# A change to a kernel

A Trainium2 kernel in raw Bass. Each change is traced through the code before it is run; then its result is given, and at the end why.

## The inputs

The reference program's inputs, by name, type and shape:

~~~text
x: float32 [32, 256, 320]
ctx_2048: float32 [32, 120, 512]
fside_S_0: float32 [256]
L0_xattn_W_q: float32 [320, 320]
L0_xattn_W_k: float32 [512, 320]
L0_xattn_W_v: float32 [512, 320]
L0_xattn_W_k_ip: float32 [512, 320]
L0_xattn_W_v_ip: float32 [512, 320]
L0_xattn_W_out: float32 [320, 320]
L0_xattn_b_out: float32 [320]
~~~

## The kernel

This version passes the check below. Parts that the changes do not touch are left out, as marked.

~~~python
import concourse.bass as bass
from concourse import mybir
from contextlib import ExitStack
B, S, C = 32, 256, 320
T_ALL, E = 120, 512
N_IP = 4
T = T_ALL - N_IP
H = 20
DH = C // H
SCALE = DH ** -0.5
SEM_SCALE = 0.5
EPS = 1e-12
P = 128
QB = S // P
KC, KE = 3, E // P
ROWS = [P, P, C - 2 * P]
PAIRS = H // 2
QUAD = 2 * DH
HU = 4
UNITS = H // HU * QB
ALL = B * UNITS
ZW = N_IP + 2 + DH
BLK = ZW + T + ZW
YW = ZW + T
CP = KC * P
KQ = 4
Q01, K_ROWS, K_TRANSPOSED, Q2 = range(KQ)
BACK = 5
PARTS = 3
COPIES = PARTS * P // QUAD
NORM_HEADS = ((0, 12), (12, H))
NORMS = len(NORM_HEADS)
def cross_attention(nc, x, xt01, xt2, ctxt, ipt, mask, wq, wk, wv, wki, wvi, wo, bo,
                    ident_c, headmask_c, ipmask_c, out):
    f32, f32r = mybir.dt.float32, mybir.dt.float32r
    ALU = mybir.AluOpType
    ACT = mybir.ActivationFunctionType
    AX = mybir.AxisListType.X
    ctx = ExitStack()
    with ctx:
        def sb(name, shape, dt=f32):
            return ctx.enter_context(nc.sbuf_tensor(name, shape, dt))
        def ps(name, shape):
            return ctx.enter_context(nc.psum_tensor(name, shape, f32))
        def sem(name):
            return ctx.enter_context(nc.semaphore(name))
        Wq = sb("Wq", [P, KC, CP])
        Wqhi, Wqlo = sb("Wqhi", [P, KC, CP], f32r), sb("Wqlo", [P, KC, CP], f32r)
        Wohi, Wolo = sb("Wohi", [P, KC, C], f32r), sb("Wolo", [P, KC, C], f32r)
        Wkhi, Wklo = sb("Wkhi", [P, KE, C], f32r), sb("Wklo", [P, KE, C], f32r)
        vchi, vclo = sb("vchi", [P, KE, C + P], f32r), sb("vclo", [P, KE, C + P], f32r)
        chi, clo = vchi[:, :, C:C + P], vclo[:, :, C:C + P]
        ident, ones = sb("ident", [P, P]), sb("ones", [P, P])
        headmask = sb("headmask", [P, 2])
        ipmask = sb("ipmask", [H * N_IP, C])
        smask = sb("smask", [P, QB])
        expo = sb("expo", [P, 1])
        ipinv = sb("ipinv", [P, B * N_IP])
        ipnorm = sb("ipnorm", [P, 1])
        kipT = sb("kipT", [P, KC, B * N_IP])
        kiphi = sb("kiphi", [P, KC, B * N_IP], f32r)
        kiplo = sb("kiplo", [P, KC, B * N_IP], f32r)
        kdiphi = sb("kdiphi", [P, KC, 2, B * N_IP], f32r)
        kdiplo = sb("kdiplo", [P, KC, 2, B * N_IP], f32r)
# ... lines 65 to 71 left out
        qhi = [sb(f"qhi{i}", [P, KC, S], f32r) for i in range(2)]
        qlo = [sb(f"qlo{i}", [P, KC, S], f32r) for i in range(2)]
# ... lines 74 to 76 left out
        kdhi, kdlo = sb("kdhi", [P, KC, 2, T_ALL], f32r), sb("kdlo", [P, KC, 2, T_ALL], f32r)
        qs = [sb(f"qs{i}", [P, PAIRS, S], f32r) for i in range(2)]
        ks = [sb(f"ks{i}", [P, PAIRS, 2 * T_ALL], f32r) for i in range(2)]
# ... lines 80 to 96 left out
        on = [on_both[:, i] for i in range(2)]
# ... lines 98 to 101 left out
        def early(buffer, k, n):
            flat = buffer[:].rearrange("p a b -> p (a b)" if len(buffer.shape) == 3 else
                                       "p a b c -> p (a b c)")
            return flat[:, 0:k * n].rearrange("p (k n) -> p k n", k=k)
# ... lines 106 to 113 left out
        vip_dram = nc.dram_tensor("vip_scratch", (B, N_IP, C), f32, kind="Internal").ap()
        wq_in, wk_in, ip_in, wvo_in = sem("wq_in"), sem("wk_in"), sem("ip_in"), sem("wvo_in")
        consts_in, vip_out = sem("consts_in"), sem("vip_out")
# ... lines 117 to 119 left out
        qs_in = [sem(f"qs_in{i}") for i in range(2)]
        ks_in = [sem(f"ks_in{i}") for i in range(2)]
        stored = [sem(f"stored{i}") for i in range(2)]
        w_high, w_split, stacks_cleared = sem("w_high"), sem("w_split"), sem("stacks_cleared")
        ip_power, ip_diag, ip_spread_mm = sem("ip_power"), sem("ip_diag"), sem("ip_spread_mm")
        preset, expo_set, ip_squared = sem("preset"), sem("expo_set"), sem("ip_squared")
        ip_norm_mm, ip_k_mm, ip_v_mm = sem("ip_norm_mm"), sem("ip_k_mm"), sem("ip_v_mm")
        kip_split, kdip_ready = sem("kip_split"), sem("kdip_ready")
        ip_floor, ip_inv, kip_ready, vip_ready = (sem("ip_floor"), sem("ip_inv"), sem("kip_ready"),
                                                  sem("vip_ready"))
        scores_mm, max_done, exp_done = sem("scores_mm"), sem("max_done"), sem("exp_done")
# ... lines 131 to 135 left out
        k_low, kd_ready, vbd_ready = sem("k_low"), sem("kd_ready"), sem("vbd_ready")
        q_low, g_spread = sem("q_low"), sem("g_spread")
        split_hi, x_split, context_split, oT_done = (sem("split_hi"), sem("x_split"),
                                                     sem("context_split"), sem("oT_done"))
# ... lines 140 to 147 left out
        N_CONSTS = 16 * 4
        def wait(eng, s, n):
            if not isinstance(n, int) or n > 0:
                eng.wait_ge(s, n)
        def is_unit(b, u):
            return not isinstance(b, int) or 0 <= UNITS * b + u < ALL
        def is_batch(b):
            return not isinstance(b, int) or 0 <= b < B
        def every_batch(eng, batch):
            for b in range(-2, B + 2):
                batch(b, b % 2, b // 2)
        def parts_in(s, pair):
            return s, 16 * COPIES * (pair + 1)
        def slot(u):
            u %= UNITS
            return slice(u % QB * H + u // QB * HU, u % QB * H + u // QB * HU + HU)
        def some_heads(t, part):
            h0, h1 = NORM_HEADS[part]
            pattern = "p (q h) z -> p q h z" if len(t.shape) == 3 else "p (q h) -> p q h"
            return t[:].rearrange(pattern, q=QB)[:, :, h0:h1]
        @block.sync
        def _(sp):
            def load_wq():
                sp.dma_start(Wq[:, 0:2, 0:C], wq[0:2 * P, :].rearrange("(k p) n -> p k n", p=P)).then_inc(
                    wq_in, 16)
                for half in range(2):
                    sp.dma_start(Wq[ROWS[2] * half:ROWS[2] * (half + 1), 2, 0:C], wq[2 * P:C, :]).then_inc(
                        wq_in, 16)
            def load_other_weights():
                for dst, src, s in ((Wk, wk, wk_in), (ipT, ipt, ip_in), (Wki, wki, ip_in), (Wvi, wvi, ip_in),
                                    (Wv, wv, wvo_in)):
                    src = src if dst is ipT else src.rearrange("(k p) n -> p k n", p=P)
                    sp.dma_start(dst[:], src).then_inc(s, 16)
                sp.dma_start(Wo[:, 0:2, :], wo[0:2 * P, :].rearrange("(k p) n -> p k n", p=P)).then_inc(
                    wvo_in, 16)
                sp.dma_start(Wo[0:ROWS[2], 2, :], wo[2 * P:C, :]).then_inc(wvo_in, 16)
                sp.dma_start(Wo[ROWS[2]:ROWS[2] + 1, 2, :], bo).then_inc(wvo_in, 16)
            def load_batch(b, par):
                sp.dma_start(xT[par][:, 0:2, :], xt01[b]).then_inc(batch_in[par], 16)
                for half in range(2):
                    sp.dma_start(xT[par][ROWS[2] * half:ROWS[2] * (half + 1), 2, :], xt2[b]).then_inc(
                        batch_in[par], 16)
                sp.dma_start(cT[par][:], ctxt[b]).then_inc(batch_in[par], 16)
            def copy_parts(stack, hi, lo, parts, s):
                for r in range(P // QUAD):
                    n = len(range(r, PAIRS, P // QUAD))
                    for i, part in enumerate(parts):
                        src = (hi, lo)[part][QUAD * r:QUAD * (r + 1), 0:n]
                        if len(src.shape) == 4:
                            src = src.rearrange("p m e t -> p m (e t)")
                        sp.dma_start(stack[QUAD * i:QUAD * (i + 1), r:PAIRS:P // QUAD, :].bitcast(f32),
                                     src.bitcast(f32)).then_inc(s, 16)
            load_wq()
            load_batch(0, 0)
            load_other_weights()
            def batch(b, par, pair):
                if is_batch(b + 3):
                    wait(sp, context_split, b + 2)
                    load_batch(b + 3, 1 - par)
                if isinstance(b, int) and b == -1:
                    sp.wait_ge(vip_ready, 1)
                    sp.dma_start(vip_dram.rearrange("b n c -> (b n) c"), vip[:]).then_inc(vip_out, 16)
                    sp.wait_ge(vip_out, 16)
                if is_batch(b):
                    wait(sp, vbd_ready, b - 1)
                    sp.dma_start(viprep[par][:], vip_dram[b].unsqueeze(0).broadcast_to(
                        [H, N_IP, C])).then_inc(vip_in[par], 16)
                    wait(sp, back_free, BACK * (b - 1))
                    sp.dma_start(xn[par][:], x[b].rearrange("(q p) c -> p q c", p=P)).then_inc(
                        xn_in[par], 16)
                if is_batch(b - 2):
                    wait(sp, back_free, BACK * (b - 1))
                    sp.dma_start(out[b - 2].rearrange("(q p) c -> p q c", p=P), y[par][:]).then_inc(
                        stored[par], 16)
                if is_batch(b + 2):
                    sp.wait_ge(kd_ready, b + 3)
                    copy_parts(ks[par], kdhi, kdlo, (0, 1, 0), ks_in[par])
                    sp.wait_ge(q_low, 2 * (b + 3))
                    copy_parts(qs[par], qhi[par], qlo[par], (0, 0, 1), qs_in[par])
            every_batch(sp, batch)
            for par in range(2):
                sp.wait_ge(stored[par], 16 * (B // 2))
        @block.tensor
        def _(pe):
            mm, tr = nc.tensor.matmul, nc.tensor.transpose
            pe.wait_ge(preset, 1)
            pe.wait_ge(w_split, 2)
            def image_prompt():
                pe.wait_ge(ip_in, 16 * 3)
                for m in range(KC):
                    for k in range(KE):
                        last = mm(yP[0][0:ROWS[m], 0, m * P:(m + 1) * P], Wki[:, k, m * P:m * P + ROWS[m]],
                                  ipT[:, k, :], start=k == 0, stop=k == KE - 1)
                last.then_inc(ip_k_mm, 1)
                pe.wait_ge(ip_squared, 1)
                for k in range(KE):
                    last = mm(transP[:, 0:1], ipT2[:, k, :], ones[:, 0:1], start=k == 0, stop=k == KE - 1)
                last.then_inc(ip_norm_mm, 1)
                for k in range(KE):
                    last = mm(scoresP[0][:, 0:C], ipT[:, k, :], Wvi[:, k, :], start=k == 0, stop=k == KE - 1)
                last.then_inc(ip_v_mm, 1)
                pe.wait_ge(ip_diag, 1)
                mm(scoresP[1][:, 0:P], ones[:], diag[:, 0, :], start=True, stop=True).then_inc(ip_spread_mm, 1)
            def units_may_start():
                pe.wait_ge(kip_ready, 1)
                pe.wait_ge(vip_ready, 1)
                pe.wait_ge(ip_inv, 1)
                pe.wait_ge(w_split, 4)
            def products_of(dst, operands):
                for n, (stationary, moving) in enumerate(operands):
                    last = mm(dst, stationary, moving, start=n == 0, stop=n == len(operands) - 1)
                return last
            def kq(b, par, pair, piece):
                if not is_batch(b):
                    return
                if piece == Q01:
                    wait(pe, vg_free, b)
                wait(pe, kq_free, KQ * b + piece)
                if piece != K_TRANSPOSED:
                    pe.wait_ge(context_split if piece == K_ROWS else x_split, b + 1)
                if piece in (Q01, Q2):
                    for m in (0, 1) if piece == Q01 else (2,):
                        cols = slice(m * P, (m + 1) * P)
                        last = products_of(sharedP[:, m % 2 * S:m % 2 * S + S], [
                            (w[:, k, cols], x_[:, k, :]) for k in range(KC - 1)
                            for w, x_ in ((Wqhi, xhi), (Wqlo, xhi), (Wqhi, xlo))] + [
                            (Wqhi[:, KC - 1, cols], x_[:, KC - 1, :]) for x_ in (xhi, xlo)])
                elif piece == K_ROWS:
                    if isinstance(b, int) and b == 0:
                        pe.wait_ge(w_split, 3)
                    last = products_of(sharedP[:, 0:C], [
                        (c[:, k, :], w[:, k, :]) for k in range(KE)
                        for c, w in ((chi, Wkhi), (chi, Wklo), (clo, Wkhi))])
                else:
                    for m in range(KC):
                        last = tr(sharedP[0:ROWS[m], m * T:(m + 1) * T], k_rows[:, m * P:m * P + ROWS[m]],
                                  ident[0:T, 0:T])
                last.then_inc(kq_mm, 1)
            def vg(b, par, pair, piece):
                if not is_batch(b):
                    return
                if isinstance(b, int) and b < 3:
                    pe.wait_ge(kq_free, KQ * (b + 1))
                else:
                    pe.wait_ge(back_free, BACK * (b - 2))
                products_of(sharedP[:, 0:C + P], [
                    (c[:, k, :], w[:, k, :]) for k in range(KE)
                    for c, w in ((chi, vchi), (chi, vclo), (clo, vchi))]).then_inc(vg_mm, 1)
            def back(b, par, pair, piece):
                if not is_batch(b):
                    return
                if piece == 0:
                    if isinstance(b, int):
                        pe.wait_ge(vg_free, min(b + 3, B))
                        pe.wait_ge(kq_free, KQ * min(b + 4, B))
                    else:
                        pe.wait_ge(kq_free, KQ * (b + 4))
                    pe.wait_ge(pip_done, b + 1)
                wait(pe, back_free, BACK * b + piece)
# ... lines 307 to 330 left out
            def scores(b, par, pair, u):
                if not is_unit(b, u):
                    return
                g, q = u // QB, u % QB
                if u == 0:
                    pe.wait_ge(*parts_in(qs_in[par], pair))
                    pe.wait_ge(*parts_in(ks_in[par], pair))
                    if isinstance(b, int) and b == 0:
                        pe.wait_ge(stacks_cleared, 1)
                wait(pe, exp_done, UNITS * b + u - 1)
                for j in range(2):
                    last = mm(scoresP[u % 2][:, 2 * T_ALL * j:2 * T_ALL * (j + 1)],
                              qs[par][:, 2 * g + j, q * P:(q + 1) * P], ks[par][:, 2 * g + j, :],
                              start=True, stop=True)
                last.then_inc(scores_mm, 1)
            def transposes(b, par, u):
                if not is_unit(b, u):
                    return
                pe.wait_ge(exp_done, UNITS * b + u + 1)
                wait(pe, probT_ready, UNITS * b + u)
                for h in range(HU):
                    last = tr(transP[0:T, h * P:(h + 1) * P], prob[:, (2 * par + u) % 4, h, :], ident[:])
                last.then_inc(trans_mm, 1)
            def products(b, par, u):
                if not is_unit(b, u):
                    return
                if u == 0:
                    pe.wait_ge(g_spread, b + 1)
                pe.wait_ge(probT_ready, UNITS * b + u + 1)
                wait(pe, zlo_done, UNITS * b + u - 1)
                for h in range(HU):
                    r = h % 2
                    last = mm(yP[u % 2][:, h // 2, r * YW:(r + 1) * YW], probT[:, u % 2, h, :],
                              rhs[par][:, u // QB * 2 + h // 2, r * ZW:r * ZW + YW], start=True, stop=True)
                last.then_inc(y_mm, 1)
            SHARED = [(back, -2, 2), (back, -2, 3), (back, -2, 4), (vg, 1, 0), (kq, 2, Q01),
                      (kq, 2, K_ROWS), (kq, 2, K_TRANSPOSED), (kq, 2, Q2), (back, -1, 0), (back, -1, 1)]
            def batch(b, par, pair):
                for u in range(UNITS):
                    what, off, piece = SHARED[u]
                    what(b + off, (par + off) % 2, pair + (par + off) // 2, piece)
                    if u == 4 and isinstance(b, int) and b == -2:
                        image_prompt()
                    if u == 0 and isinstance(b, int) and b == -1:
                        units_may_start()
                    if u + 2 < UNITS:
                        scores(b, par, pair, u + 2)
                    else:
                        scores(b + 1, 1 - par, pair + par, u + 2 - UNITS)
                    transposes(b, par, u)
                    if u:
                        products(b, par, u - 1)
                    else:
                        products(b - 1, 1 - par, UNITS - 1)
            every_batch(pe, batch)
        @block.scalar
        def _(act):
            copy = nc.scalar.copy
            act.dma_start(ident[:], ident_c).then_inc(consts_in, 16)
            act.dma_start(headmask[:], headmask_c).then_inc(consts_in, 16)
            act.dma_start(ipmask[:], ipmask_c).then_inc(consts_in, 16)
            act.dma_start(smask[:], mask).then_inc(consts_in, 16)
            act.wait_ge(preset, 1)
            act.wait_ge(wq_in, 16 * 3)
            nc.scalar.mul(Wqhi[:], Wq[:], SCALE).then_inc(w_high, 1)
            def wk_high():
                act.wait_ge(wk_in, 16)
                copy(Wkhi[:], Wk[:]).then_inc(w_high, 1)
            def wv_wo_high():
                act.wait_ge(wvo_in, 16 * 4)
                copy(vchi[:, :, 0:C], Wv[:]).then_inc(w_high, 1)
                copy(Wohi[:, 0:2, :], Wo[:, 0:2, :])
                copy(Wohi[0:ROWS[2] + 1, 2, :], Wo[0:ROWS[2] + 1, 2, :]).then_inc(w_high, 1)
            def image_prompt():
                act.wait_ge(ip_k_mm, 1)
                copy(kipT[:, 0:2, :], yP[0][:, 0, 0:2 * P].rearrange("p (m n) -> p m n", m=2))
                copy(kipT[0:ROWS[2], 2, :], yP[0][0:ROWS[2], 0, 2 * P:3 * P]).then_inc(kip_ready, 1)
                act.wait_ge(ip_v_mm, 1)
                copy(vip[:], scoresP[0][:, 0:C]).then_inc(vip_ready, 1)
                act.wait_ge(ip_spread_mm, 1)
                copy(ipinv[:], scoresP[1][:, 0:P]).then_inc(ip_inv, 1)
            def kq(b, par, pair, piece):
                if not is_batch(b):
                    return
                act.wait_ge(kq_mm, KQ * b + piece + 1)
                if piece == Q01:
                    if not isinstance(b, int) or b > 1:
                        act.wait_ge(*parts_in(qs_in[par], pair - 1))
                    q = sharedP[:, 0:2 * S].rearrange("p (m s) -> p m s", m=2)
                    copy(qhi[par][:, 0:2, :], q)
                    copy(qlo[par][:, 0:2, :].bitcast(f32), q).then_inc(kq_free, 1)
                elif piece == Q2:
                    copy(qhi[par][0:ROWS[2], 2, :], sharedP[0:ROWS[2], 0:S])
                    copy(qlo[par][0:ROWS[2], 2, :].bitcast(f32), sharedP[0:ROWS[2], 0:S]).then_inc(kq_free, 1)
                elif piece == K_ROWS:
                    wait(act, kd_ready, b)
                    copy(k_rows, sharedP[0:T, 0:C]).then_inc(kq_free, 1)
                else:
                    for r, m0, m1 in ((P, 0, 2), (ROWS[2], 2, 3)):
                        k = sharedP[0:r, m0 * T:m1 * T].rearrange("p (m t) -> p m t", t=T)
                        copy(khi[0:r, m0:m1], k)
                        last = copy(klo[0:r, m0:m1].bitcast(f32), k)
                    last.then_inc(kq_free, 1)
            def vg(b, par, pair, piece):
                if not is_batch(b):
                    return
                act.wait_ge(vg_mm, b + 1)
                wait(act, y_mm, UNITS * (b - 1))
                copy(rhs[par][:, 0, ZW:YW], sharedP[0:T, C:C + T])
                copy(ip_products[:], sharedP[0:T, C + T:C + T_ALL])
                for r in range(2):
                    at = r * YW + ZW - DH
                    last = copy(rhs[par][:, :, at:at + DH],
                                sharedP[0:T, 0:C].rearrange("p (j r d) -> p r j d", r=2, d=DH)[:, r])
                last.then_inc(vg_free, 1)
            def back(b, par, pair, piece):
                if not is_batch(b):
                    return
                if piece < 3:
                    act.wait_ge(back_mm, BACK * b + piece + 1)
                if piece == 0:
                    copy(pipT[:], sharedP[0:H * N_IP, 0:S]).then_inc(back_free, 1)
                elif piece == 1:
                    copy(oThi[:, 0:2, :], sharedP[:, 0:2 * S].rearrange("p (m s) -> p m s", m=2)
                         ).then_inc(oT_done, 1)
                elif piece == 2:
                    copy(oThi[0:ROWS[2], 2, :], sharedP[0:ROWS[2], 0:S]).then_inc(oT_done, 1)
            def split(b, par, pair, piece):
                if not is_batch(b):
                    return
                if piece == 0:
                    act.wait_ge(batch_in[par], 64 * (pair + 1))
                    wait(act, kq_mm, KQ * b)
                    copy(xhi[:], xT[par][:]).then_inc(split_hi, 1)
                else:
                    wait(act, vg_mm, b)
                    copy(vchi[:, :, C:C + T_ALL], cT[par][:]).then_inc(split_hi, 1)
            def evac_trans(b, par, u):
                if not is_unit(b, u):
                    return
                act.wait_ge(trans_mm, UNITS * b + u + 1)
                wait(act, y_mm, UNITS * b + u - 1)
                copy(probT[:, u % 2, :, :], transP[0:T, :].rearrange("t (h s) -> t h s", h=HU)
                     ).then_inc(probT_ready, 1)
            def exp_unit(b, par, u):
                if not is_unit(b, u):
                    return
                act.wait_ge(max_done, UNITS * b + u + 1)
                wait(act, yp_done, UNITS * b + u - 3)
                if u == 0:
                    wait(act, fused_done, b - 1)
                sc = scoresP[u % 2][:, 0:HU * T_ALL].rearrange("p (h t) -> p h t", h=HU)
                copy(sip[par][:, slot(u), :], sc[:, :, T:T_ALL])
                for h in range(HU):
                    last = nc.scalar.activation(prob[:, (2 * par + u) % 4, h, :], sc[:, h, 0:T], ACT.Exp,
                                                bias=negmax[:, u % 2, h:h + 1])
                last.then_inc(exp_done, 1)
            BANK_FIRST = (0, 8, 9)
            SHARED = [(back, -2, 2), (back, -2, 3), (back, -2, 4), (vg, 1, 0), (kq, 2, Q01),
                      (kq, 2, K_ROWS), (kq, 2, K_TRANSPOSED), (kq, 2, Q2), (back, -1, 0), (back, -1, 1)]
            def batch(b, par, pair):
                for u in range(UNITS):
                    what, off, piece = SHARED[u]
                    if u in BANK_FIRST:
                        what(b + off, (par + off) % 2, pair + (par + off) // 2, piece)
                    if u + 1 < UNITS:
                        exp_unit(b, par, u + 1)
                    else:
                        exp_unit(b + 1, 1 - par, 0)
                    if u not in BANK_FIRST:
                        what(b + off, (par + off) % 2, pair + (par + off) // 2, piece)
                    evac_trans(b, par, u)
                    if u == 4 and is_batch(b - 1):
                        act.wait_ge(fsh_done, b)
                        wait(act, pip_done, b - 1)
                        nc.scalar.activation(fexp[:], fsh[:], ACT.Exp).then_inc(fexp_done, 1)
                    if u in (1, 3):
                        split(b + 2, par, pair + 1, u // 3)
                    if isinstance(b, int) and b == -2:
                        if u == 1:
                            wk_high()
                        if u == 4:
                            image_prompt()
                            wv_wo_high()
            every_batch(act, batch)
        @block.vector
        def _(dve):
            v = nc.vector
            v.memset(ones[:], 1.0)
            v.memset(Wq[:, :, C:CP], 0.0)
            for t in (khi, klo, kipT):
                v.memset(t[ROWS[2]:, 2, :].bitcast(f32), 0.0)
            for t in (vchi, vclo):
                v.memset(t[:, :, C + T_ALL:].bitcast(f32), 0.0)
            for i in range(2):
                for r in range(2):
                    v.memset(rhs[i][:, :, r * YW + N_IP:r * YW + N_IP + 1], 1.0)
                    v.memset(rhs[i][:, :, r * YW + N_IP + 1:r * YW + N_IP + 2], 0.0)
            v.memset(oTlo[ROWS[2]:ROWS[2] + 1, 2, :].bitcast(f32), 0.0)
            v.memset(oThi[ROWS[2]:ROWS[2] + 1, 2, :].bitcast(f32), 1.0).then_inc(preset, 1)
            dve.wait_ge(w_high, 1)
            v.scalar_tensor_tensor(Wqlo[:], Wq[:], SCALE, Wqhi[:].bitcast(f32), ALU.mult,
                                   ALU.subtract).then_inc(w_split, 1)
            dve.wait_ge(w_split, 1)
            low_rows = slice(ROWS[2], P)
            v.tensor_copy(Wqhi[low_rows, 2, :], Wqlo[low_rows, 2, :].bitcast(f32)).then_inc(w_split, 1)
            def one_off_work():
                dve.wait_ge(w_high, 2)
                v.tensor_tensor(Wklo[:], Wk[:], Wkhi[:].bitcast(f32), ALU.subtract).then_inc(w_split, 1)
                dve.wait_ge(ip_in, 16 * 3)
                v.tensor_tensor(ipT2[:], ipT[:], ipT[:], ALU.mult).then_inc(ip_squared, 1)
                dve.wait_ge(ip_norm_mm, 1)
                v.tensor_scalar(ipnorm[:], transP[:, 0:1], EPS * EPS, 1.0 / SEM_SCALE ** 2,
                                ALU.max, ALU.mult).then_inc(ip_floor, 1)
                dve.wait_ge(kip_ready, 1)
                v.tensor_copy(kiphi[:], kipT[:]).then_inc(kip_split, 1)
                dve.wait_ge(kip_split, 1)
                v.tensor_tensor(kiplo[:], kipT[:], kiphi[:].bitcast(f32), ALU.subtract).then_inc(kip_split, 1)
                dve.wait_ge(ip_power, 1)
                dve.wait_ge(consts_in, N_CONSTS)
                v.tensor_scalar(diag[:, 0, :], ident[:], ipnorm[:], None, ALU.mult).then_inc(ip_diag, 1)
                dve.wait_ge(w_high, 4)
                v.tensor_tensor(vclo[:, :, 0:C], Wv[:], vchi[:, :, 0:C].bitcast(f32), ALU.subtract)
                v.tensor_tensor(Wolo[:, 0:2, :], Wo[:, 0:2, :], Wohi[:, 0:2, :].bitcast(f32), ALU.subtract)
                last_rows = slice(0, ROWS[2] + 1)
                v.tensor_tensor(Wolo[last_rows, 2, :], Wo[last_rows, 2, :], Wohi[last_rows, 2, :].bitcast(f32),
                                ALU.subtract).then_inc(w_split, 1)
            def clear_stacks():
                for i in range(2):
                    v.memset(qs[i][PARTS * QUAD:, :, :].bitcast(f32), 0.0)
                    last = v.memset(ks[i][PARTS * QUAD:, :, :].bitcast(f32), 0.0)
                last.then_inc(stacks_cleared, 1)
            def evac_zlo(b, par, u):
                if not is_unit(b, u):
                    return
                if u == 0:
                    wait(dve, on_done, b - 1)
                z = yP[u % 2][:, :, 0:2 * (YW + T)].rearrange("p k (r x) -> p k r x", r=2)[:, :, :, 0:ZW]
                last = v.tensor_copy(zlo[par][:, slot(u), :].rearrange("p (k r) z -> p k r z", r=2), z)
                last.then_inc(zlo_done, 1)
            def row_max(b, par, u):
                if not is_unit(b, u):
                    return
                sc = scoresP[u % 2][:, 0:HU * T_ALL].rearrange("p (h t) -> p h t", h=HU)
                dve.wait_ge(scores_mm, UNITS * b + u + 1)
                wait(dve, exp_done, UNITS * b + u - 1)
                v.tensor_reduce(negmax[:, u % 2, :], sc[:, :, 0:T], AX, ALU.max, negate=True
                                ).then_inc(max_done, 1)
# ... lines 579 to 608 left out
            def split_x(b, par):
                if not is_batch(b):
                    return
                dve.wait_ge(split_hi, 2 * b + 1)
                v.tensor_tensor(xlo[:], xT[par][:], xhi[:].bitcast(f32), ALU.subtract).then_inc(x_split, 1)
            def norms(b, par, part):
                if not is_batch(b):
                    return
                dve.wait_ge(zlo_done, UNITS * b + NORM_HEADS[part][1] // HU * QB)
                l = some_heads(zlo[par], part)[:, :, :, N_IP]
                v.scalar_tensor_tensor(some_heads(floor2, part), l, EPS * EPS, l, ALU.mult,
                                       ALU.mult).then_inc(floor_done, 1)
                wait(dve, on_done, b)
                v.reciprocal(some_heads(rl, part), l).then_inc(rl_done, 1)
                dve.wait_ge(floor_done, NORMS * b + part + 1)
                wait(dve, rnorm_done, NORMS * b)
                v.tensor_tensor(some_heads(norm2c, part), some_heads(norm2[par], part),
                                some_heads(floor2, part), ALU.max).then_inc(norm2c_done, 1)
            def per_head(t):
                return t[:].unsqueeze(2).broadcast_to([P, QB * H, N_IP])
            def ip_scores(b, par):
                if not is_batch(b):
                    return
                dve.wait_ge(rnorm_done, NORMS * (b + 1))
                v.tensor_tensor(cosn[:], zlo[par][:, :, 0:N_IP], per_head(rnorm), ALU.mult).then_inc(cos_done, 1)
                dve.wait_ge(cos_done, b + 1)
                dve.wait_ge(exp_done, UNITS * (b + 1))
# ... lines 636 to 641 left out
            def ip_probs(b, par):
# ... lines 643 to 649 left out
                v.tensor_tensor(fscale[:].rearrange("p (q h) -> p q h", q=QB),
                                frec[:].rearrange("p (q h) -> p q h", q=QB),
                                smask[:].unsqueeze(2).broadcast_to([P, QB, H]), ALU.mult).then_inc(fscale_done, 1)
                dve.wait_ge(fscale_done, b + 1)
                wait(dve, back_mm, BACK * (b - 1))
                v.tensor_tensor(pip[par][:].rearrange("p q (h n) -> p (q h) n", n=N_IP), fexp[:],
                                per_head(fscale), ALU.mult).then_inc(pip_done, 1)
            def low_output(b, piece):
                if not is_batch(b):
                    return
                dve.wait_ge(oT_done, 2 * b + piece)
                if piece == 1:
                    v.tensor_tensor(oTlo[:, 0:2, :], sharedP[:, 0:2 * S].rearrange("p (m s) -> p m s", m=2),
                                    oThi[:, 0:2, :].bitcast(f32), ALU.subtract).then_inc(back_free, 1)
                else:
                    v.tensor_tensor(oTlo[0:ROWS[2], 2, :], sharedP[0:ROWS[2], 0:S],
                                    oThi[0:ROWS[2], 2, :].bitcast(f32), ALU.subtract).then_inc(back_free, 1)
            def output(b, par, pair, q):
                if not is_batch(b):
                    return
                dve.wait_ge(back_mm, BACK * b + 4 + q)
                if q == 0:
                    dve.wait_ge(xn_in[par], 16 * (pair + 1))
                    wait(dve, stored[par], 16 * pair)
                v.tensor_tensor(y[par][:, q, :], sharedP[:, 0:C], xn[par][:, q, :], ALU.add).then_inc(back_free, 1)
            def batch(b, par, pair):
                for u in range(UNITS):
                    if u + 1 < UNITS:
                        row_max(b, par, u + 1)
                    else:
                        row_max(b + 1, 1 - par, 0)
                    if u >= 2:
                        y_times_p(b, par, u - 2)
                        evac_zlo(b, par, u - 2)
                    else:
                        y_times_p(b - 1, 1 - par, u - 2 + UNITS)
                        evac_zlo(b - 1, 1 - par, u - 2 + UNITS)
                    if u == 4:
                        g_blocks(b + 1, 1 - par)
                    if u == 1:
                        norms(b - 1, 1 - par, 1)
                    if u == 8:
                        norms(b, par, 0)
                    if u == 2:
                        split_x(b + 2, par)
                        if isinstance(b, int) and b == -2:
                            one_off_work()
                        if isinstance(b, int) and b == -1:
                            clear_stacks()
                    if u == 9:
                        low_output(b - 1, 1)
                    if u == 0:
                        low_output(b - 2, 2)
                    if u in (1, 2):
                        output(b - 2, par, pair - 1, u - 1)
                    if u == 3:
                        ip_scores(b - 1, 1 - par)
                    if u == 5:
                        ip_probs(b - 1, 1 - par)
            every_batch(dve, batch)
        @block.gpsimd
        def _(pool):
            g = nc.gpsimd
            def spread(dst, k, n):
                return g.tensor_tensor(dst, k.unsqueeze(2).broadcast_to([P, KC, 2, n]),
                                       headmask[:].unsqueeze(1).unsqueeze(3).broadcast_to([P, KC, 2, n]),
                                       ALU.mult)
            g.memset(expo[:], -0.5).then_inc(expo_set, 1)
            pool.wait_ge(expo_set, 1)
            pool.wait_ge(consts_in, N_CONSTS)
            def divide(b, par):
                if not is_batch(b):
                    return
                pool.wait_ge(rl_done, NORMS * (b + 1))
                wait(pool, back_mm, BACK * (b - 1))
                g.tensor_tensor(on[par][:].rearrange("p q (h d) -> p (q h) d", d=DH),
                                zlo[par][:, :, ZW - DH:ZW],
                                rl[:].unsqueeze(2).broadcast_to([P, QB * H, DH]), ALU.mult).then_inc(on_done, 1)
            def split_context(b, par):
                if not is_batch(b):
                    return
                pool.wait_ge(split_hi, 2 * b + 2)
                pool.wait_ge(x_split, b + 1)
                g.tensor_tensor(vclo[:, :, C:C + T_ALL], cT[par][:], vchi[:, :, C:C + T_ALL].bitcast(f32),
                                ALU.subtract).then_inc(context_split, 1)
            def low_q(b, par, piece):
                if not is_batch(b):
                    return
                pool.wait_ge(kq_free, KQ * b + 1 + piece)
                t = (slice(0, P), slice(0, 2)) if piece == Q01 else (slice(0, ROWS[2]), slice(2, 3))
                g.tensor_tensor(qlo[par][t], qlo[par][t].bitcast(f32), qhi[par][t].bitcast(f32),
                                ALU.subtract).then_inc(q_low, 1)
            def k_blocks(b, par, pair):
                if not is_batch(b):
                    return
                pool.wait_ge(kq_free, KQ * b + K_TRANSPOSED + 1)
                g.tensor_tensor(klo[:], klo[:].bitcast(f32), khi[:].bitcast(f32), ALU.subtract).then_inc(k_low, 1)
                if not isinstance(b, int) or b > 0:
                    pool.wait_ge(*parts_in(ks_in[1 - par], pair - 1 + par))
                spread(kdhi[:, :, :, 0:T], khi[:].bitcast(f32), T)
                pool.wait_ge(k_low, b + 1)
                spread(kdlo[:, :, :, 0:T], klo[:].bitcast(f32), T)
                if isinstance(b, int) and b == 0:
                    pool.wait_ge(kdip_ready, 1)
                wait(pool, scores_mm, UNITS * (b - 1))
                cols = bass.ds(b * N_IP, N_IP)
                for m in range(KC):
                    g.tensor_copy(kdhi[:, m, :, T:T_ALL], kdiphi[:, m, :, cols].bitcast(f32))
                    last = g.tensor_copy(kdlo[:, m, :, T:T_ALL], kdiplo[:, m, :, cols].bitcast(f32))
                last.then_inc(kd_ready, 1)
            def vip_blocks(b, par, pair):
                if not is_batch(b):
                    return
                pool.wait_ge(vip_in[par], 16 * (pair + 1))
                wait(pool, back_mm, BACK * (b - 1))
                g.tensor_tensor(vbd[par][:], viprep[par][:], ipmask[:], ALU.mult).then_inc(vbd_ready, 1)
            def inverse_norms(b, part):
                if not is_batch(b):
                    return
                pool.wait_ge(norm2c_done, NORMS * b + part + 1)
                wait(pool, cos_done, b)
                h0, h1 = NORM_HEADS[part]
                g.tensor_tensor(some_heads(rnorm, part), some_heads(norm2c, part),
                                expo[:].unsqueeze(2).broadcast_to([P, QB, h1 - h0]), ALU.pow).then_inc(rnorm_done, 1)
            def batch(b, par, pair):
                for u in range(UNITS):
                    if u == 4:
                        split_context(b + 2, par)
                        if isinstance(b, int) and b == -2:
                            pool.wait_ge(ip_floor, 1)
                            g.tensor_tensor(ipnorm[:], ipnorm[:], expo[:], ALU.pow).then_inc(ip_power, 1)
                    if u == 2:
                        inverse_norms(b - 1, 1)
                        divide(b - 1, 1 - par)
                    if u == 9:
                        inverse_norms(b, 0)
                    if u == 6:
                        low_q(b + 2, par, Q01)
                    if u == 6 and isinstance(b, int) and b == -2:
                        pool.wait_ge(kip_split, 2)
                        spread(kdiphi[:], kiphi[:].bitcast(f32), B * N_IP)
                        spread(kdiplo[:], kiplo[:].bitcast(f32), B * N_IP).then_inc(kdip_ready, 1)
                    if u == 7:
                        k_blocks(b + 2, par, pair + 1)
                    if u == 8:
                        low_q(b + 2, par, Q2)
                    if u == 0:
                        vip_blocks(b - 1, 1 - par, pair - 1 + par)
            every_batch(pool, batch)
def kernel(**inputs):
    import numpy as np
    import concourse.bacc as bacc
    from concourse.bass_utils import run_bass_kernel_spmd
    f = {k: np.asarray(a) for k, a in inputs.items()}
    x, c = f["x"], f["ctx_2048"]
    xt = x.transpose(0, 2, 1)
    ct = c.transpose(0, 2, 1).reshape(B, KE, P, T_ALL)
    ip = c[:, T:, :].reshape(B * N_IP, KE, P)
    heads_of_rows = np.arange(P) // DH
    arrays = {
# ... lines 810 to 818 left out
        "ident": np.eye(P, dtype=np.float32),
        "headmask": (heads_of_rows[:, None] % 2 == np.arange(2)[None]).astype(np.float32),
        "ipmask": (np.arange(H * N_IP)[:, None] // N_IP == np.arange(C)[None] // DH).astype(np.float32),
    }
    nc = bacc.Bacc("TRN2", target_bir_lowering=False, num_devices=1)
    ins, args = {}, []
    for name, a in arrays.items():
        a = np.ascontiguousarray(a)
        ins[f"in_{name}"] = a
        args.append(nc.dram_tensor(f"in_{name}", a.shape, mybir.dt.from_np(a.dtype), kind="ExternalInput").ap())
    args.append(nc.dram_tensor("out_y", (B, S, C), mybir.dt.float32, kind="ExternalOutput").ap())
# ... lines 830 to 833 left out
~~~

## The check

Each version is built for the chip and then run in the instruction-level simulator with its race detector on. The run must end, and the outputs must be finite and agree with the reference within bounds. A version can fail by a data race, a semaphore race, a deadlock, NaN or inf, wrong values, a read of memory that it has not written, or a refusal by the build. The simulator fills memory that was never written with NaN and refuses most reads of bytes that still belong to an earlier tile.

## Change 1, to the kernel above

~~~diff
--- before.py
+++ after.py
@@ -24,7 +24,7 @@
 YW = ZW + T
 CP = KC * P
 KQ = 4
-Q01, K_ROWS, K_TRANSPOSED, Q2 = range(KQ)
+Q01, Q2, K_ROWS, K_TRANSPOSED = range(KQ)
 BACK = 5
 PARTS = 3
 COPIES = PARTS * P // QUAD
@@ -158,6 +158,15 @@
                 batch(b, b % 2, b // 2)
         def parts_in(s, pair):
             return s, 16 * COPIES * (pair + 1)
+        def copy_parts(queue, stack, hi, lo, parts, s):
+            for r in range(P // QUAD):
+                n = len(range(r, PAIRS, P // QUAD))
+                for i, part in enumerate(parts):
+                    src = (hi, lo)[part][QUAD * r:QUAD * (r + 1), 0:n]
+                    if len(src.shape) == 4:
+                        src = src.rearrange("p m e t -> p m (e t)")
+                    queue.dma_start(stack[QUAD * i:QUAD * (i + 1), r:PAIRS:P // QUAD, :].bitcast(f32),
+                                    src.bitcast(f32)).then_inc(s, 16)
         def slot(u):
             u %= UNITS
             return slice(u % QB * H + u // QB * HU, u % QB * H + u // QB * HU + HU)
@@ -188,15 +197,6 @@
                     sp.dma_start(xT[par][ROWS[2] * half:ROWS[2] * (half + 1), 2, :], xt2[b]).then_inc(
                         batch_in[par], 16)
                 sp.dma_start(cT[par][:], ctxt[b]).then_inc(batch_in[par], 16)
-            def copy_parts(stack, hi, lo, parts, s):
-                for r in range(P // QUAD):
-                    n = len(range(r, PAIRS, P // QUAD))
-                    for i, part in enumerate(parts):
-                        src = (hi, lo)[part][QUAD * r:QUAD * (r + 1), 0:n]
-                        if len(src.shape) == 4:
-                            src = src.rearrange("p m e t -> p m (e t)")
-                        sp.dma_start(stack[QUAD * i:QUAD * (i + 1), r:PAIRS:P // QUAD, :].bitcast(f32),
-                                     src.bitcast(f32)).then_inc(s, 16)
             load_wq()
             load_batch(0, 0)
             load_other_weights()
@@ -220,10 +220,12 @@
                     sp.dma_start(out[b - 2].rearrange("(q p) c -> p q c", p=P), y[par][:]).then_inc(
                         stored[par], 16)
                 if is_batch(b + 2):
+                    if b > -2:
+                        sp.wait_ge(q_low, 2 * (b + 3))
+                        wait(sp, scores_mm, UNITS * (b + 1))
+                        copy_parts(sp, qs[par], qhi[par], qlo[par], (0, 0, 1), qs_in[par])
                     sp.wait_ge(kd_ready, b + 3)
-                    copy_parts(ks[par], kdhi, kdlo, (0, 1, 0), ks_in[par])
-                    sp.wait_ge(q_low, 2 * (b + 3))
-                    copy_parts(qs[par], qhi[par], qlo[par], (0, 0, 1), qs_in[par])
+                    copy_parts(sp, ks[par], kdhi, kdlo, (0, 1, 0), ks_in[par])
             every_batch(sp, batch)
             for par in range(2):
                 sp.wait_ge(stored[par], 16 * (B // 2))
@@ -246,13 +248,13 @@
                 for k in range(KE):
                     last = mm(scoresP[0][:, 0:C], ipT[:, k, :], Wvi[:, k, :], start=k == 0, stop=k == KE - 1)
                 last.then_inc(ip_v_mm, 1)
+            def image_prompt_norms():
                 pe.wait_ge(ip_diag, 1)
                 mm(scoresP[1][:, 0:P], ones[:], diag[:, 0, :], start=True, stop=True).then_inc(ip_spread_mm, 1)
             def units_may_start():
                 pe.wait_ge(kip_ready, 1)
                 pe.wait_ge(vip_ready, 1)
                 pe.wait_ge(ip_inv, 1)
-                pe.wait_ge(w_split, 4)
             def products_of(dst, operands):
                 for n, (stationary, moving) in enumerate(operands):
                     last = mm(dst, stationary, moving, start=n == 0, stop=n == len(operands) - 1)
@@ -286,6 +288,8 @@
             def vg(b, par, pair, piece):
                 if not is_batch(b):
                     return
+                if b == 0:
+                    pe.wait_ge(w_split, 4)
                 if isinstance(b, int) and b < 3:
                     pe.wait_ge(kq_free, KQ * (b + 1))
                 else:
@@ -364,14 +368,16 @@
                               rhs[par][:, u // QB * 2 + h // 2, r * ZW:r * ZW + YW], start=True, stop=True)
                 last.then_inc(y_mm, 1)
             SHARED = [(back, -2, 2), (back, -2, 3), (back, -2, 4), (vg, 1, 0), (kq, 2, Q01),
-                      (kq, 2, K_ROWS), (kq, 2, K_TRANSPOSED), (kq, 2, Q2), (back, -1, 0), (back, -1, 1)]
+                      (kq, 2, Q2), (kq, 2, K_ROWS), (kq, 2, K_TRANSPOSED), (back, -1, 0), (back, -1, 1)]
             def batch(b, par, pair):
                 for u in range(UNITS):
                     what, off, piece = SHARED[u]
                     what(b + off, (par + off) % 2, pair + (par + off) // 2, piece)
-                    if u == 4 and isinstance(b, int) and b == -2:
+                    if u == 7 and b == -2:
                         image_prompt()
-                    if u == 0 and isinstance(b, int) and b == -1:
+                    if u == 3 and b == -1:
+                        image_prompt_norms()
+                    if u == 8 and b == -1:
                         units_may_start()
                     if u + 2 < UNITS:
                         scores(b, par, pair, u + 2)
@@ -405,8 +411,10 @@
                 act.wait_ge(ip_k_mm, 1)
                 copy(kipT[:, 0:2, :], yP[0][:, 0, 0:2 * P].rearrange("p (m n) -> p m n", m=2))
                 copy(kipT[0:ROWS[2], 2, :], yP[0][0:ROWS[2], 0, 2 * P:3 * P]).then_inc(kip_ready, 1)
+            def image_prompt_values():
                 act.wait_ge(ip_v_mm, 1)
                 copy(vip[:], scoresP[0][:, 0:C]).then_inc(vip_ready, 1)
+            def image_prompt_norms():
                 act.wait_ge(ip_spread_mm, 1)
                 copy(ipinv[:], scoresP[1][:, 0:P]).then_inc(ip_inv, 1)
             def kq(b, par, pair, piece):
@@ -487,7 +495,7 @@
                 last.then_inc(exp_done, 1)
             BANK_FIRST = (0, 8, 9)
             SHARED = [(back, -2, 2), (back, -2, 3), (back, -2, 4), (vg, 1, 0), (kq, 2, Q01),
-                      (kq, 2, K_ROWS), (kq, 2, K_TRANSPOSED), (kq, 2, Q2), (back, -1, 0), (back, -1, 1)]
+                      (kq, 2, Q2), (kq, 2, K_ROWS), (kq, 2, K_TRANSPOSED), (back, -1, 0), (back, -1, 1)]
             def batch(b, par, pair):
                 for u in range(UNITS):
                     what, off, piece = SHARED[u]
@@ -509,9 +517,15 @@
                     if isinstance(b, int) and b == -2:
                         if u == 1:
                             wk_high()
-                        if u == 4:
+                        if u == 7:
                             image_prompt()
                             wv_wo_high()
+                            image_prompt_values()
+                    if b == -1 and u == 0:
+                        act.wait_ge(q_low, 2)
+                        copy_parts(act, qs[0], qhi[0], qlo[0], (0, 0, 1), qs_in[0])
+                    if b == -1 and u == 3:
+                        image_prompt_norms()
             every_batch(act, batch)
         @block.vector
         def _(dve):
@@ -534,6 +548,11 @@
             dve.wait_ge(w_split, 1)
             low_rows = slice(ROWS[2], P)
             v.tensor_copy(Wqhi[low_rows, 2, :], Wqlo[low_rows, 2, :].bitcast(f32)).then_inc(w_split, 1)
+            def spread_ip(dst, k):
+                n = B * N_IP
+                return v.tensor_tensor(dst[:], k[:].bitcast(f32).unsqueeze(2).broadcast_to([P, KC, 2, n]),
+                                       headmask[:].unsqueeze(1).unsqueeze(3).broadcast_to([P, KC, 2, n]),
+                                       ALU.mult)
             def one_off_work():
                 dve.wait_ge(w_high, 2)
                 v.tensor_tensor(Wklo[:], Wk[:], Wkhi[:].bitcast(f32), ALU.subtract).then_inc(w_split, 1)
@@ -546,8 +565,11 @@
                 v.tensor_copy(kiphi[:], kipT[:]).then_inc(kip_split, 1)
                 dve.wait_ge(kip_split, 1)
                 v.tensor_tensor(kiplo[:], kipT[:], kiphi[:].bitcast(f32), ALU.subtract).then_inc(kip_split, 1)
+                dve.wait_ge(consts_in, N_CONSTS)
+                spread_ip(kdiphi, kiphi)
+                dve.wait_ge(kip_split, 2)
+                spread_ip(kdiplo, kiplo).then_inc(kdip_ready, 1)
                 dve.wait_ge(ip_power, 1)
-                dve.wait_ge(consts_in, N_CONSTS)
                 v.tensor_scalar(diag[:, 0, :], ident[:], ipnorm[:], None, ALU.mult).then_inc(ip_diag, 1)
                 dve.wait_ge(w_high, 4)
                 v.tensor_tensor(vclo[:, :, 0:C], Wv[:], vchi[:, :, 0:C].bitcast(f32), ALU.subtract)
@@ -775,9 +797,6 @@
                 for u in range(UNITS):
                     if u == 4:
                         split_context(b + 2, par)
-                        if isinstance(b, int) and b == -2:
-                            pool.wait_ge(ip_floor, 1)
-                            g.tensor_tensor(ipnorm[:], ipnorm[:], expo[:], ALU.pow).then_inc(ip_power, 1)
                     if u == 2:
                         inverse_norms(b - 1, 1)
                         divide(b - 1, 1 - par)
@@ -785,14 +804,13 @@
                         inverse_norms(b, 0)
                     if u == 6:
                         low_q(b + 2, par, Q01)
-                    if u == 6 and isinstance(b, int) and b == -2:
-                        pool.wait_ge(kip_split, 2)
-                        spread(kdiphi[:], kiphi[:].bitcast(f32), B * N_IP)
-                        spread(kdiplo[:], kiplo[:].bitcast(f32), B * N_IP).then_inc(kdip_ready, 1)
                     if u == 7:
+                        low_q(b + 2, par, Q2)
+                    if u == 8:
                         k_blocks(b + 2, par, pair + 1)
-                    if u == 8:
-                        low_q(b + 2, par, Q2)
+                        if b == -2:
+                            pool.wait_ge(ip_floor, 1)
+                            g.tensor_tensor(ipnorm[:], ipnorm[:], expo[:], ALU.pow).then_inc(ip_power, 1)
                     if u == 0:
                         vip_blocks(b - 1, 1 - par, pair - 1 + par)
             every_batch(pool, batch)
~~~

### Trace

1. The diff, in its order.
 - `Q01, Q2, K_ROWS, K_TRANSPOSED = range(KQ)`: piece numbers on `kq_mm` and `kq_free`.
 - `copy_parts` becomes shared and takes `queue`.
 - SP: for `b > -2` the `qs` copy goes ahead of `ks`, with a new `scores_mm` wait. Batch 0's `qs` copy leaves SP.
 - PE: `image_prompt` moves to b=-2 u=7, `image_prompt_norms` is at b=-1 u=3, and `units_may_start` is at b=-1 u=8 without `w_split` 4, which moves to `vg(0)`. `SHARED` is reordered.
 - ACT: image-prompt work is split in three; `qs[0]` DMAs are issued at b=-1 u=0. `SHARED` is reordered.
 - DVE: `spread_ip` writes `kdiphi` and `kdiplo` before the `ip_power` wait.
 - Pool: those spreads are removed; `ip_power` goes behind `k_blocks` at u=8; `low_q` Q2 is at u=7.

2. Renumbering. For batch 0, PE waits `kq_free` 0, 1, 2, 3 before its four pieces, and ACT waits `kq_mm` 1, 2, 3, 4. `low_q` waits `kq_free` 1 and 2; `k_blocks` waits 4. For batch 5 the bases are 20, so Q2 is freed at 22 and K_TRANSPOSED at 24. Both `SHARED` lists follow the same order. K_TRANSPOSED waits `kq_free` 4b+3, which is `k_rows` evacuated. `khi` is overwritten only after K_ROWS passed `wait(act, kd_ready, b)`, so the earlier `k_blocks` is finished. The counts agree.

3. Can the start deadlock? ACT at b=-2 does `split` and `wk_high` at u=1. DVE then does `split_x(0)` and gives `w_split` 3. PE runs Q01, Q2, K_ROWS, K_TRANSPOSED, then `image_prompt`. Its `ip_squared` wait is met by DVE, which needs only `ip_in` by then. `ip_k_mm` frees ACT for `kip_ready`. DVE then gives `kip_split` 1, `kip_split` 2 and `kdip_ready` before it waits `ip_power`. Pool waits `kdip_ready` inside `k_blocks(0)`, then `ip_floor`, which DVE gave earlier, and gives `ip_power`. DVE goes on to `ip_diag`, then `w_high` 4, which ACT gives in `wv_wo_high`. No cycle here.

4. The next stretch. PE at b=-1 u=3 waits `w_split` 4 in `vg(0)`; DVE gives it without needing anything from PE at b=-1. PE then runs the diagonal product, and ACT at u=3 evacuates it after `vg(0)` and `split(1, 1)`; the latter needs `vg_mm` 1, already given. `units_may_start` at u=8 is met. `scores(0, 0)` is issued at that same u=8, after it, so `scoresP[0]` and `scoresP[1]` have been read out by ACT. `transP` has been read for `ip_floor`, and `yP[0]` for `kip_ready`. The PSUM reuse is ordered.

5. `qs` ordering. Previously `kd_ready` stood before the `qs` copy, and `k_blocks(b+2)` waited `scores_mm` 10(b+1). The moved copy states that wait: SP b=0 waits `q_low` 6 and `scores_mm` 10; SP b=10 waits 26 and 110; the last, b=29, waits 64 and 300. So the scores that read `qs[par]` have completed before the overwrite. Those scores are issued at u up to 7 of the same iteration and do not need the new copy, so SP can proceed.

6. Could `qs_in[0]` be met by increments from two queues? ACT issues 4 x 3 = 12 DMAs of 16, giving 192, and both PE and ACT wait for 192. SP's next increments on it need `q_low` 6 and `scores_mm` 10. `scores_mm` 10 follows PE's 192 wait, and `q_low` 6 follows ACT's own 192 wait before `qhi[0]` is rewritten. Each wait needs all twelve completions, as the Trainium skill requires of DMA semaphores. No ambiguous value remains.

7. Is ACT's DMA reading finished `qhi` and `qlo`? It waits `q_low` 2, given by Pool after `kq_free` 2. That covers the ACT copies and both Pool subtractions. Batch 0 is loaded into `qs[0]` once; `clear_stacks` touches rows 96 and up, while the copy writes rows 0 to 95. Closed by `act.wait_ge(q_low, 2)`.

8. `spread_ip` operands. `kdiphi` reads `kiphi` after `kip_split` 1; `kdiplo` reads `kiplo` after `kip_split` 2; `headmask` is behind `consts_in` 64. All operands start at partition 0, so the VectorE quadrant hang in the Trainium skill does not arise. The shapes are [P, 3, 2, 128], the same tensor_tensor form that Pool ran. `kdip_ready` rides on the second spread, and Pool reads both buffers only behind it.

9. Staged weights: `early` lays them inside later buffers, and those assignments are left out. Is `clear_stacks` still behind the prompt's matmuls? `w_high` 4 no longer implies `ip_v_mm`. However, just before `clear_stacks`, `split_x(1)` waits `split_hi` 3, which ACT gives at b=-1 u=1, after `image_prompt_values`. So `ip_v_mm` is covered. The ACT `qs[0]` DMA also follows ACT's `ip_v_mm` wait, and PE completes matmuls in order, as the Trainium skill states.

10. The `ks[0]` copy waits only `kd_ready` 1, whose chain passes `ip_k_mm` and `ip_norm_mm` but not `ip_v_mm`. Before, the whole prompt block preceded K_ROWS. If `Wvi` or `ipT` lived in `ks[0]`, this would be unordered; likewise if `diag` lived in a stack. The home lines are left out, so this stays an exposure and not a finding. For `qs[1]`, `q_low` 4 follows `kq(1)` on PE, behind `vg(0)` with `w_split` 4 and behind `image_prompt_norms`.

11. `ipinv` is now written after `vg(0)` is evacuated. A reader relying on `vg_free` 1 alone would be early. `g_blocks` and `y_times_p` are left out; PE's score work is behind `ip_inv`. An `ip_inv` wait in `g_blocks(0)` would not deadlock, since PE and ACT reach it without DVE's later work. Nothing printed shows an early reader.

12. Removed `w_split` 4 in `units_may_start`: the users are `vclo`, first read in `vg(0)` with the new wait, and `Wolo`, read in `back`, later on PE. `vchi` is covered too, since DVE waited `w_high` 4.

13. Weighing. No printed chain breaks, and the counts, cycles, PSUM reuse and queue handover all close. The riskiest new access is ACT's copy into `qs[0]`, closed by `q_low` 2 and the preceding `ip_v_mm` wait. The remaining doubt is a data race through hidden staging homes or a hidden `ipinv` reader. The forecast is a pass, with that reservation.

Verdict before the run: it passes the check (chance of passing: 62 in 100).

### Result

The version passed the check. It also gave the right result on a Trainium2 chip.

## Why change 1 passed

A near version failed with a data race:

~~~text
RaceCondition: Single-core race (core 0)
WRITE(qs0) without proper synchronization with prior op READ(qs0) which is PE instruction #220, but this WRITE is only synchronized with PE instructions through #197. The current op is SDMA packets on HWDGE queue of SP (qSPDynamicHW) engines 0,1,2,3,4,5,6,7,8,9,10,11,12,13,14,15 (#66 on engine 0).
Prior Instruction I-1517 :  PE Matmult wait:S[exp_done]>=7 out=[dt.float32@scoresP0_set:[[512, 128], [1, 240]]] in=[dt.float32r@ks0_set+1920:[[2400, 128], [1, 240]], dt.float32r@qs0_set+2048:[[2560, 128], [1, 128]]] start_tensor_calc=True stop_tensor_calc=True tile_size=(128, 128) tile_position=(0, 0) 
[cut]
~~~

From that version to this one:

~~~diff
--- before.py
+++ after.py
@@ -223,4 +223,5 @@
                     if b > -2:
                         sp.wait_ge(q_low, 2 * (b + 3))
+                        wait(sp, scores_mm, UNITS * (b + 1))
                         copy_parts(sp, qs[par], qhi[par], qlo[par], (0, 0, 1), qs_in[par])
                     sp.wait_ge(kd_ready, b + 3)
~~~

The place where it could most easily have broken is SP's `copy_parts(sp, qs[par], qhi[par], qlo[par], (0, 0, 1), qs_in[par])`, which now precedes `sp.wait_ge(kd_ready, b + 3)`. Before, `kd_ready` protected it indirectly: Pool's `k_blocks` passes `wait(pool, scores_mm, UNITS * (b - 1))`, which for batch b+2 is 10(b+1).

`q_low` cannot replace that. At b=0 it asks for 6, and PE now issues batch 2's Q2 product at u=5. The scores of batch 0's unit 8 are issued at u=6, and those of unit 9 at u=7.

The near version lacked `wait(sp, scores_mm, UNITS * (b + 1))`. Its message names a `WRITE(qs0)` on SP's queue against a PE read of `qs0_set+2048`, in a matmul with `wait:S[exp_done]>=7`. From the code, 7 = 10·0+8-1 and 2048 = 8·256, so this is batch 0, unit 8, j=0. The write is likely the batch 2 copy. SP was ordered with PE only through #197, while the read is #220.

With the added line, SP waits for `scores_mm` 10, so all ten units of batch 0 have finished reading. The deciding rule comes from the code and the message: a DMA's overwrite of a buffer that PE reads must be ordered after PE's last read of it.

The trace in hindsight. The forecast was right. Step 5 decided it: it found the `scores_mm` wait that `kd_ready` used to carry, and its values 10, 110 and 300 recount.

Step 12 has a false phrase: "`vclo`, first read in `vg(0)`". K_ROWS of batch 0 reads `clo`, which is `vclo[:, :, C:C + P]`, at b=-2. Only columns 0:C, the ones behind `w_split` 4, are first read in `vg(0)`.

Step 13 ranked ACT's copy into `qs[0]` as riskiest; the near run broke at SP's copy, already closed in step 5.

Steps 9, 10 and 11 met left-out lines. The passing check reported no race from the staging homes or from an early `ipinv` reader in this version; where the homes lie stays unprinted.

To carry over. When a copy is moved ahead of a wait, list the readers that the wait covered through another engine's chain, and check that the waits left before the copy still cover the last of them.
